# A change to a kernel

A Trainium2 kernel in raw Bass. Each change is traced through the code before it is run; then its result is given, and at the end why.

## The inputs

From the reference program:

~~~python
kernel_name = 'mk_conv_attn_hybrid_d4_conv_nchw512_r4_acbb0f'
~~~

The reference program's inputs, by name, type and shape:

~~~text
x: float32 [16, 128, 16, 16]
L0_conv_conv_w: float32 [32, 128, 1, 1]
L0_conv_conv_b: float32 [32]
L0_conv_conv_k_w: float32 [1, 2, 1, 1]
L0_conv_conv_k_b: float32 [1]
L0_conv_conv_k2_w: float32 [1, 2, 1, 1]
L0_conv_conv_k2_b: float32 [1]
L0_conv_conv_kernel_w: float32 [25, 1, 1, 1]
L0_conv_conv_kernel_b: float32 [25]
L0_conv_conv_kernel2_w: float32 [9, 1, 1, 1]
L0_conv_conv_kernel2_b: float32 [9]
L0_conv_adap_bias: float32 [32]
L0_conv_atrous_bias: float32 [32]
L0_conv_fuse_w: float32 [128, 64, 1, 1]
L0_conv_fuse_b: float32 [128]
L2_attn_Wq: float32 [128, 128]
L2_attn_bq: float32 [128]
L2_attn_Wk: float32 [128, 128]
L2_attn_bk: float32 [128]
L2_attn_Wv: float32 [128, 128]
L2_attn_bv: float32 [128]
L2_attn_Wo: float32 [128, 128]
L2_attn_bo: float32 [128]
L2_ffn_router_w: float32 [8, 128]
L2_ffn_w_gate: float32 [8, 128, 256]
L2_ffn_w_up: float32 [8, 128, 256]
L2_ffn_w_down: float32 [8, 256, 128]
L3_attn_Wq: float32 [128, 128]
L3_attn_Wkv: float32 [256, 128]
L3_ffn_Wg: float32 [128, 8]
L3_ffn_W: float32 [8, 128, 512]
L3_ffn_V: float32 [8, 128, 512]
L3_ffn_W2: float32 [8, 512, 128]
~~~

## The kernel

This version passes the check below. Parts that the changes do not touch are left out, as marked.

~~~python
from contextlib import ExitStack
import concourse.bass as bass
from concourse import mybir
F32 = mybir.dt.float32
F32R = mybir.dt.float32r
U32 = mybir.dt.uint32
I32 = mybir.dt.int32
ALU = mybir.AluOpType
ACT = mybir.ActivationFunctionType
AX_X = mybir.AxisListType.X
P = 128
N, C, H, W = 16, 128, 16, 16
PIX = H * W
TOK = N * PIX
TILES = TOK // P
GN_GROUP = C // 32
CM = 32
QUADS = P // CM
KS = 5
TAP_TILES = 9
# ... lines 21 to 25 left out
    def __init__(self, eng, sem, base=0):
        self.eng, self.sem, self.n = eng, sem, base
# ... lines 28 to 31 left out
class Kit:
    used = []
    def __init__(self, nc, ctx):
        self.nc, self.ctx = nc, ctx
    def sb(self, name, shape, dt=F32):
        return self.ctx.enter_context(self.nc.sbuf_tensor(name, shape, dt))
    def sem(self, name):
        s = self.ctx.enter_context(self.nc.semaphore(name))
        Kit.used.append(s)
        return s
class Step:
    def __init__(self, i, c, width):
        self.i, self.c, self.width = i, c, width
    def __add__(self, d):
        return Step(self.i, self.c + d, self.width)
    @property
    def n(self):
        return self.width * self.i + self.c
    @property
    def round(self):
        return self.i + self.c // self.width
    @property
    def b(self):
        return self.c % 2
    @property
    def b4(self):
        return self.c % 4
    @property
    def reuses(self):
        return not (isinstance(self.i, int) and self.c < self.width)
def pipeline(eng, stages, items, width=4):
    lags = [lag for lag, _ in stages]
    start, end = max(lags) + width, items - 1 + min(lags)
    rounds = (end - start) // width
    def step(at, known=None):
        for lag, body in stages:
            item = None if known is None else known - lag
            if item is None or 0 <= item < items:
# ... lines 70 to 78 stand in the diff
    numbers = sorted(s.num for s in Kit.used)
# ... lines 80 to 88 left out
def variances(nc, step, stats, tmp, out, count):
    step(nc.vector.tensor_tensor(tmp, stats[:, :, 1], stats[:, :, 4], ALU.subtract))
# ... lines 91 to 97 stand in the diff
    with ExitStack() as ctx:
        k = Kit(nc, ctx)
        xn = top.T[:].rearrange("p t c -> p (t c)")
        cw = k.sb("cw", [P, P])
        cb = k.sb("cb", [P, 1])
        fuse = k.sb("fuse", [P, P])
        ab = k.sb("ab", [2 * CM, 1])
        fb = k.sb("fb", [P, 1])
        taps = k.sb("taps", [P, 4, TAP_TILES])
        scal = k.sb("scal", [P, 6])
        gavg = top.gavg
        stats = k.sb("stats", [P, N, 6])
# ... lines 110 to 117 left out
        counts = k.sb("counts", [P, 2, TAP_TILES])
# ... lines 119 to 124 stand in the diff
        x_in = [k.sem(f"x_in{i}") for i in range(4)]
        w_in, taps_in = k.sem("w_in"), k.sem("taps_in")
        pool_chain, dve_chain = k.sem("pool_chain_a"), k.sem("dve_chain_a")
        consts_ready, pads_ready, own_ready = k.sem("consts_ready"), k.sem("pads_ready"), k.sem("own_rd")
        mean_ready, mean_ps, var_ready, var_ps = (k.sem(s) for s in ("mean_rd", "mean_ps", "var_rd", "var_ps"))
        std_ready, xn_ready = k.sem("std_ready"), k.sem("xn_ready")
        pooled_ready, g_ps, g_ready, bias_ps = (k.sem(s) for s in ("pooled_rd", "g_ps", "g_rd", "bias_ps"))
        feat_ps, feat_act, shift_ready, gk_ready = (k.sem(s) for s in ("feat_ps", "feat_act", "shift_rd", "gk_rd"))
        w_ready, conv_ps, y_ready, out_ps, out_read = (
            k.sem(s) for s in ("w_rd", "conv_ps", "y_rd", "out_ps", "out_read"))
# ... lines 135 to 140 stand in the diff
        block = ctx.enter_context(nc.Block(no_gpsimd_drain=True))
        @block.sync
        def _(sp):
            for i in range(4):
                sp.dma_start(X[:, i * (TOK // 4):(i + 1) * (TOK // 4)],
                             x_dram[:, i * (TOK // 4):(i + 1) * (TOK // 4)]).then_inc(x_in[i], 16)
            for dst, src in ((cw, cw_dram), (cb, cb_dram), (fuse, fuse_dram), (ab, ab_dram), (fb, fb_dram)):
# ... lines 148 to 153 stand in the diff
            step(nc.gpsimd.memset(top.ident[:], 1.0))
            step(nc.gpsimd.affine_select(out=top.ident[:], in_=top.ident[:], compare_op=ALU.is_equal, fill=0.0,
# ... lines 156 to 159 left out
                                         pattern=[[-GN_GROUP, P // GN_GROUP], [0, GN_GROUP]], channel_multiplier=1))
# ... lines 161 to 166 stand in the diff
            act.wait_ge(std_ready, 1)
            nc.scalar.activation(top.rstd[:], VAR, ACT.Sqrt, bias=top.eps5[:]).then_inc(std_ready, 1)
            act.wait_ge(shift_ready, 1)
# ... lines 170 to 196 left out
        def _(pe):
# ... lines 198 to 233 left out
            def fused(pair):
                pe.wait_ge(y_ready, pair + 1)
                if pair >= 2:
                    pe.wait_ge(out_read, pair - 1)
                for a in range(2):
# ... lines 239 to 244 stand in the diff
            for pair in range(PAIRS):
                if pair + 1 < PAIRS:
                    features(pair + 1)
# ... lines 248 to 253 stand in the diff
            step = Chain(dve, dve_chain)
            nc.vector.memset(top.eps5[:], GN_EPS).then_inc(std_ready, 1)
# ... lines 256 to 323 left out
            def outputs(pair):
# ... lines 325 to 328 left out
                last.then_inc(out_read, 1)
                dve.wait_ge(out_read, pair + 1)
                for n in (2 * pair, 2 * pair + 1):
                    nc.vector.bn_stats(top.gn_stats[:, n, :], X[:, image(n)])
            stationary(0)
            for pair in range(PAIRS):
                if pair + 1 < PAIRS:
# ... lines 336 to 341 stand in the diff
# ... lines 342 to 353 left out
        mean_ready, mean_ps, var_ready, var_ps, std_ready, norm_ready = (
            k.sem(s) for s in ("b_mean_rd", "b_mean_ps", "b_var_rd", "b_var_ps", "b_std_rd", "b_norm_rd"))
        pad_ready, rows_half, rows_ready, mid_ready, tok_ps, tok_ready = (
            k.sem(s) for s in ("pad_rd", "rows_half", "rows_rd", "mid_rd", "tok_ps", "tok_rd"))
        MEAN, VAR = ps[:, 4, 0:N], ps[:, 4, N:2 * N]
        image = lambda n: X[:, bass.ds(n * PIX, PIX)]
        block = ctx.enter_context(nc.Block(no_gpsimd_drain=True))
# ... lines 361 to 396 left out
            def transpose(at, first, last):
                pe.wait_ge(mid_ready, at.n + 1)
                pe.wait_ge(tok_ready, at.n + 1)
                for half in range(2):
                    o = ps[:, at.b4, half * P:(half + 1) * P]
                    row = half * P
                    nc.tensor.matmul(o, rows[:, at.b4, row:row + P], top.ident[:], start=True, stop=False)
                    nc.tensor.matmul(o, rows[:, at.b4, row + 2 * W:row + 2 * W + P], top.ident[:], start=False,
                                     stop=False)
                    ins = nc.tensor.matmul(o, mid[:, at.b4, row:row + P], top.ident[:], start=False, stop=True)
                ins.then_inc(tok_ps, 1)
# ... lines 408 to 436 left out
def keep_warm(nc, top, products, bank, rhs=None):
# ... lines 438 to 440 left out
def prepare_norm(nc, top, block, k, tag):
    chain, var_ready, std_ready, norm_ready = (
        k.sem(f"{tag}_{s}") for s in ("ln_chain", "ln_var_rd", "ln_std_rd", "ln_rd"))
    tmp = k.sb(f"{tag}_ln_tmp", [P, TILES])
# ... lines 445 to 457 stand in the diff
    eng.sem_inc(passed, 1)
def image_loop(eng, body):
# ... lines 460 to 464 left out
class AttentionWeights:
# ... lines 466 to 473 stand in the diff
        self.bo = k.sb("bo", [P, 2, P])
        self.loaded = k.sem("attention_weights_in")
# ... lines 476 to 482 stand in the diff
def softmax_attention(nc, top, weights):
    T, ps, ident = top.T, top.ps, top.ident
    NH, HD = 8, 16
    HG = 4
    SCALE = HD ** -0.5
    ROW_MAX = HD
    with ExitStack() as ctx:
        k = Kit(nc, ctx)
        wq, wk, wv, wo = weights.wq, weights.wk, weights.wv, weights.wo
        bq, bk, bv, bo = weights.bq, weights.bk, weights.bv, weights.bo
# ... lines 493 to 497 left out
        xn = k.sb("xn_c", [P, 2, 2, C])
        xT = k.sb("xT_c", [P, 2, PIX])
# ... lines 500 to 509 left out
        prob = k.sb("prob", [P, NH, 2, PIX])
        heads_T = k.sb("heads_T", [P, 2, PIX])
# ... lines 512 to 519 stand in the diff
            k.sem(f"c_{s}") for s in ("q_rd", "k_rd", "q_low_rd", "qa_rd", "ka_rd", "kl_rd", "kb_rd", "v_rd"))
        max_ps, max_ready, maxT_ps, qb_ready, score_ps, prob_ready = (
            k.sem(f"c_{s}") for s in ("max_ps", "max_rd", "maxT_ps", "qb_rd", "score_ps", "prob_rd"))
        pv_ps, headsT_ready, heads_ps, inv_ready, heads_ready, att_ps, att_ready, out_ps, bo_added, tok_ready = (
            k.sem(f"c_{s}") for s in ("pv_ps", "headsT_rd", "heads_ps", "inv_rd", "heads_rd", "att_ps", "att_rd",
                                      "out_ps", "bo_added", "tok_rd"))
        Q = ps[:, 4, :].rearrange("p (g t) -> p g t", g=2)
        MAXT = Q
# ... lines 528 to 537 stand in the diff
# ... lines 538 to 544 left out
        def image_exists(known, ahead):
            return known is None or 0 <= known + ahead < N
        def images_up_to(n, known):
# ... lines 548 to 553 stand in the diff
            pool.wait_ge(masks_ready, 1)
# ... lines 555 to 584 left out
        def _(act):
# ... lines 586 to 603 left out
            def values(m, b, first=False):
                act.wait_ge(v_ps, m + 1)
# ... lines 606 to 612 stand in the diff
                    act.wait_ge(pv_ps, 2 * n - 1 + h // HG)
                nc.scalar.activation(prob[:, h].rearrange("p t q -> p (t q)"), ps[:, h % 2, :], ACT.Exp,
                                     scale=SCALE).then_inc(prob_ready, 1)
# ... lines 616 to 653 left out
        def _(pe):
            pe.wait_ge(w_in, 9 * 16)
            def transpose(m, b, first=False):
                pe.wait_ge(xn_ready, m + 1)
                if not first:
                    pe.wait_ge(v_ready, m)
                for t in range(2):
                    last = nc.tensor.transpose(XT[:, t * P:(t + 1) * P], xn[:, b, t, :], ident[:])
                last.then_inc(xT_ps, 1)
# ... lines 663 to 671 left out
            def project_k(m, b, first=False):
                if not first:
                    pe.wait_ge(k_ready, m)
                for g in range(2):
                    last = nc.tensor.matmul(K[:, g], wk[:, g, :], xT[:, b, :], start=True, stop=True)
                last.then_inc(k_ps, 1)
# ... lines 678 to 684 stand in the diff
# ... lines 685 to 746 left out
# ... lines 747 to 753 stand in the diff
                await_max_banks(m, h, True)
                for t in range(2):
# ... lines 756 to 761 stand in the diff
# ... lines 762 to 811 left out
        def _(dve):
# ... lines 813 to 842 left out
            def normalise(n):
# ... lines 844 to 847 left out
                nc.vector.tensor_tensor(heads[:].rearrange("p t (h d) -> p (t h) d", d=HD), h[:, :, 1:1 + HD],
                                        inv[:].unsqueeze(2).broadcast_to([P, 2 * NH, HD]),
                                        ALU.mult).then_inc(heads_ready, 1)
# ... lines 851 to 858 stand in the diff
            normed(0, 0, True)
# ... lines 860 to 899 left out
        last = nc.vector.bn_stats(top.ln_stats[:, bass.ds(t, 1), :].rearrange("p a s -> p (a s)"),
                                  top.T[:, bass.ds(t, 1), :].rearrange("p a c -> p (a c)"))
# ... lines 902 to 906 left out
class Moe:
    E, TOP = 8, 2
    SLOT_TILES = (TOP * TOK + E * (P - 1)) // P
    def __init__(self, nc, k, hidden, tag, tables):
# ... lines 911 to 916 left out
        self.xn_dram = nc.dram_tensor(f"{tag}_normed", [TOK, C], F32, kind="Internal").ap()
        rows = P * self.SLOT_TILES if self.by_slot else TOK * self.TOP
        self.y_dram = nc.dram_tensor(f"{tag}_results", [rows, C], F32, kind="Internal").ap()
# ... lines 920 to 926 left out
class WeightSplit:
    WIDTH = 512
    def __init__(self, nc, k, moe, w_in_dram):
        self.nc, self.moe, self.dram = nc, moe, w_in_dram
        self.per_expert = 2 * moe.F // self.WIDTH
        self.pieces = moe.E * self.per_expert
        self.raw = k.sb(f"{moe.tag}_raw", [P, 2, self.WIDTH])
        self.loaded = [k.sem(f"{moe.tag}_raw_in{b}") for b in range(2)]
        self.high_ready, self.low_ready = k.sem(f"{moe.tag}_w_high_rd"), k.sem(f"{moe.tag}_w_low_rd")
    def piece(self, w, i):
        e, c = divmod(i, self.per_expert)
        return w[:, e, c * self.WIDTH:(c + 1) * self.WIDTH]
    def load(self, sp, i):
        if i >= 2:
            sp.wait_ge(self.low_ready, i - 1)
        sp.dma_start(self.raw[:, i % 2, :], self.piece(self.dram, i)).then_inc(self.loaded[i % 2], 16)
    def high_on_scalar(self, act, i):
        act.wait_ge(self.loaded[i % 2], 16 * (i // 2 + 1))
        self.nc.scalar.activation(self.piece(self.moe.w_high, i), self.raw[:, i % 2, :],
                                  ACT.Copy).then_inc(self.high_ready, 1)
    def high_on_pool(self, pool, i):
        pool.wait_ge(self.loaded[i % 2], 16 * (i // 2 + 1))
        self.nc.gpsimd.tensor_copy(self.piece(self.moe.w_high, i), self.raw[:, i % 2, :]).then_inc(self.high_ready, 1)
    def low(self, eng, vector, i):
        eng.wait_ge(self.high_ready, i + 1)
        vector.tensor_tensor(self.piece(self.moe.w_low, i), self.raw[:, i % 2, :], self.piece(self.moe.w_high, i),
                             ALU.subtract).then_inc(self.low_ready, 1)
def linear_attention(nc, top, wq_dram, wkv_dram, first):
    T, ps, ident = top.T, top.ps, top.ident
    NH, HD = 8, 16
# ... lines 957 to 959 left out
    with ExitStack() as ctx:
# ... lines 961 to 969 left out
        xn = k.sb("e_xn", [P, 2, 2, C])
        xT = k.sb("e_xT", [P, 2, PIX])
# ... lines 972 to 978 left out
# ... lines 979 to 984 stand in the diff
        first_added, combined, stats_ready, var_ready, log_ready, rstd_ready, shift_ready = (
            k.sem(f"e_{s}") for s in ("first_added", "combined", "stats_rd", "var_rd", "log_rd", "rstd_rd", "shift_rd"))
        xn_ready, xT_ps, xT_ready, q_ps, kv_ps, q_parts, kv_parts, qf_ready, kf_ready = (
            k.sem(f"e_{s}") for s in ("xn_rd", "xT_ps", "xT_rd", "q_ps", "kv_ps", "q_parts", "kv_parts",
# ... lines 989 to 999 stand in the diff
            sp.dma_start(wq[:], wq_dram).then_inc(w_in, 16)
            sp.dma_start(wkv[:], wkv_dram).then_inc(w_in, 16)
# ... lines 1002 to 1027 left out
        def _(act):
# ... lines 1029 to 1051 left out
            def parts(at, first, last):
# ... lines 1053 to 1058 left out
                act.wait_ge(sum_ps, at.n + 1)
# ... lines 1060 to 1066 stand in the diff
            pe.sem_inc(xT_ps, 2)
            pe.sem_inc(sum_ps, 2)
            pe.sem_inc(out_ps, 2)
            def transpose(at, first, last):
                pe.wait_ge(xn_ready, at.n + 1)
                pe.wait_ge(q_parts, at.n + 1)
                for t in range(2):
                    ins = nc.tensor.transpose(XT(at.b)[:, t * P:(t + 1) * P], xn[:, at.b, t, :], ident[:])
                ins.then_inc(xT_ps, 1)
# ... lines 1076 to 1088 left out
                ins.then_inc(sum_ps, 1)
            def output(at, first, last):
                pe.wait_ge(sum_ready, at.n + 3)
                pe.wait_ge(heads_ready, at.n + 1)
                for t in range(2):
# ... lines 1094 to 1100 stand in the diff
                dve.sem_inc(s, 1)
# ... lines 1102 to 1160 left out
            def statistics(at, first_item, last):
                dve.wait_ge(tok_ready, at.n + 3)
# ... lines 1163 to 1169 stand in the diff
    GROUP = 4
    NEVER = 4.0 * TOK
    def group_loop(eng, body):
        groups = TILES // GROUP
# ... lines 1174 to 1179 left out
    with ExitStack() as ctx:
# ... lines 1181 to 1190 stand in the diff
        both = sb("both", [P, TILES, E])
        best = sb("best", [P, 2, TILES])
        rank = sb("rank", [P, TILES])
# ... lines 1194 to 1211 left out
        before = sb("before", [P, P])
# ... lines 1213 to 1216 left out
        found = sb("found", [P, 2, SLOT_TILES])
# ... lines 1218 to 1226 stand in the diff
        PLACE = ps[:, 4, 0:TILES * E]
# ... lines 1228 to 1249 stand in the diff
            nc.gpsimd.iota(multiples[:], pattern=[[P, TILES]], base=0, channel_multiplier=0, **whole)
            nc.gpsimd.iota(number[:], pattern=[[1, TILES]], base=1, channel_multiplier=TILES, **whole)
            nc.gpsimd.memset(ones[:], 1.0)
# ... lines 1253 to 1258 stand in the diff
                    split.low(pool, nc.gpsimd, i)
# ... lines 1260 to 1283 stand in the diff
            def columns(g, b, first, last):
                act.wait_ge(tile_ready, g + 1)
                act.wait_ge(table_ps, g + 1)
                for t in range(GROUP):
                    ins = nc.scalar.activation(column[:, b, t], tile_hot[:, b, t], ACT.Copy,
                                               scale=number[:, bass.ds(g * GROUP + t, 1)])
                ins.then_inc(column_ready, 1)
            group_loop(act, columns)
# ... lines 1292 to 1319 stand in the diff
# ... lines 1320 to 1333 left out
# ... lines 1334 to 1353 stand in the diff
                step(nc.vector.tensor_tensor(same[:], same[:], by_expert(descending[:]), ALU.mult))
                step(nc.vector.tensor_reduce(rank[:], same[:], AX_X, ALU.max))
# ... lines 1356 to 1363 stand in the diff
            src, shift = total[:], 1
            for i in range(5):
                dst = scan[:, i % 2]
# ... lines 1367 to 1423 left out
def experts(nc, top, moe, split=None, out=None):
    ps, ident = top.ps, top.ident
# ... lines 1426 to 1430 left out
    with ExitStack() as ctx:
        k = Kit(nc, ctx)
        sb = lambda name, shape, dt=F32: k.sb(f"{tag}_{name}", shape, dt)
        sem = lambda *names: [k.sem(f"{tag}_{s}") for s in names]
        xg = sb("xg", [P, 4, C])
        xT = sb("x_high", [P, 2, P], F32R)
# ... lines 1437 to 1442 left out
        STEP = TILES // PARTS
# ... lines 1444 to 1451 left out
        xT_ps, x_high_ready, x_ready, gu_ps, silu_ready, h_ready, h_ps, hT_ready, y_ps, y_ready = sem(
            "xT_ps", "x_high_rd", "x_rd", "gu_ps", "silu_rd", "h_rd", "h_ps", "hT_rd", "y_ps", "y_rd")
# ... lines 1454 to 1460 left out
        block = ctx.enter_context(nc.Block(no_gpsimd_drain=True))
# ... lines 1462 to 1658 left out
class Top:
    def __init__(self, nc, ctx):
        k = Kit(nc, ctx)
        self.X = k.sb("X", [P, TOK])
        self.T = k.sb("T", [P, TILES, C])
        self.ps = ctx.enter_context(nc.psum_tensor("ps", [P, 8, 512], F32))
        self.ident = k.sb("ident", [P, P])
        self.pool_scratch = k.sb("pool_scratch", [P, 1])
        self.gavg = k.sb("gavg", [P, P])
        self.eps5 = k.sb("eps5", [P, 1])
# ... lines 1669 to 1671 left out
# ... lines 1672 to 1677 stand in the diff
    idx1 = np.zeros((TAP_TILES, QUADS), np.int64)
# ... lines 1679 to 1689 left out
    fuse = i["L0_conv_fuse_w"].reshape(C, 2 * CM).T
    out = {
        "x": i["x"].transpose(1, 0, 2, 3).reshape(C, TOK),
        "cw": np.tile(i["L0_conv_conv_w"].reshape(CM, C).T, (1, QUADS)),
        "cb": np.tile(i["L0_conv_conv_b"].reshape(CM, 1), (QUADS, 1)),
        "fuse": np.tile(fuse, (2, 1)),
# ... lines 1696 to 1711 left out
    out |= {
# ... lines 1713 to 1716 left out
        "bq": as_partitions(heads_apart(i["L2_attn_bq"][None], 0, 2)),
# ... lines 1718 to 1723 stand in the diff
# ... lines 1724 to 1732 left out
def program(nc, d, out):
# ... lines 1734 to 1740 stand in the diff
                sp, *[d[n] for n in ("wq", "wk", "wv", "wo", "bq", "bk", "bv", "bo")]))
# ... lines 1742 to 1744 left out
        second = Moe(nc, Kit(nc, ctx), 512, "f", None)
        with ExitStack() as layer:
            k = Kit(nc, layer)
# ... lines 1748 to 1760 stand in the diff
# ... lines 1761 to 1770 left out
~~~

## The check

Each version is built for the chip and then run in the instruction-level simulator with its race detector on. The run must end, and the outputs must be finite and agree with the reference within bounds. A version can fail by a data race, a semaphore race, a deadlock, NaN or inf, wrong values, a read of memory that it has not written, or a refusal by the build. The simulator fills memory that was never written with NaN and refuses most reads of bytes that still belong to an earlier tile.

## Change 1, to the kernel above

~~~diff
--- before.py
+++ after.py
@@ -70,9 +70,10 @@
                 body(at + -lag, item == 0, item == items - 1)
     for s in range(min(lags), start):
         step(Step(0, s, width), s)
-    with eng.Fori(0, rounds) as i:
-        for c in range(width):
-            step(Step(i, start + c, width))
+    if rounds > 0:
+        with eng.Fori(0, rounds) as i:
+            for c in range(width):
+                step(Step(i, start + c, width))
     for s in range(start + width * rounds, items + max(lags)):
         step(Step(0, s, width), s)
 def clear_semaphores(nc):
@@ -91,7 +92,8 @@
     step(nc.vector.scalar_tensor_tensor(tmp, tmp, 0.25, tmp, ALU.mult, ALU.mult))
     step(nc.vector.tensor_tensor(out, stats[:, :, 2], stats[:, :, 5], ALU.add))
     return nc.vector.scalar_tensor_tensor(out, out, 1.0 / count, tmp, ALU.mult, ALU.add)
-def adaptive_conv(nc, top, x_dram, cw_dram, cb_dram, fuse_dram, ab_dram, fb_dram, taps_dram, scal_dram):
+def adaptive_conv(nc, top, x_dram, cw_dram, cb_dram, fuse_dram, ab_dram, fb_dram, taps_dram, scal_dram,
+                  router_drams, wo_T_dram, bo_dram):
     X, ps = top.X, top.ps
     PAIRS = N // 2
     GRID = H + KS - 1
@@ -119,6 +121,13 @@
         gk = k.sb("gk", [P, 2, N, TAP_TILES])
         cbias = k.sb("cbias", [P, 1])
         own = k.sb("own_channel", [P, CM])
+        raw_routers = k.sb("raw_routers", [P, 2, Moe.E])
+        wo_T = k.sb("wo_T", [P, P])
+        bo = k.sb("bo_column", [P, 1])
+        bo_wide = k.sb("bo_wide", [P, P])
+        average = k.sb("average", [P, P])
+        router_in, average_ready, bo_ready, centre_ps, centred, fold_ps, folded = (
+            k.sem(s) for s in ("router_in", "average_rd", "bo_rd", "centre_ps", "centred", "fold_ps", "folded"))
         wdiag = k.sb("wdiag", [P, 2, 2, TAP_TILES, 2, CM])
         fmap = k.sb("fmap", [P, 2, 2, GRID * GRID])
         y = k.sb("y_conv", [P, 2, PIX])
@@ -135,6 +144,8 @@
         FEAT = lambda a: ps[:, a, 0:GRID * GRID]
         Y = lambda pair: ps[:, 2 + pair % 2, 0:PIX]
         OUT = lambda pair, a: ps[:, 4 + 2 * (pair % 2) + a, 0:PIX]
+        CENTRE = ps[:, 7, PIX:PIX + 2 * Moe.E]
+        FOLD = ps[:, 7, PIX + 2 * Moe.E:PIX + 4 * Moe.E]
         MEAN, VAR = ps[:, 4, 0:N], ps[:, 4, N:2 * N]
         G, BIAS = ps[:, 5, 0:N], ps[:, 5, N:N + 1]
         image = lambda n: slice(n * PIX, (n + 1) * PIX)
@@ -148,6 +159,10 @@
                 sp.dma_start(dst[:], src).then_inc(w_in, 16)
             sp.dma_start(taps[:], taps_dram).then_inc(taps_in, 16)
             sp.dma_start(scal[:], scal_dram.partition_broadcast(P)).then_inc(taps_in, 16)
+            for i in range(2):
+                sp.dma_start(raw_routers[:, i, :], router_drams[i]).then_inc(router_in, 16)
+            sp.dma_start(wo_T[:], wo_T_dram).then_inc(router_in, 16)
+            sp.dma_start(bo[:], bo_dram).then_inc(router_in, 16)
         @block.gpsimd
         def _(pool):
             step = Chain(pool, pool_chain)
@@ -161,6 +176,10 @@
             nc.gpsimd.affine_select(out=gv, in_=gv, compare_op=ALU.is_ge, fill=0.0, base=GN_GROUP - 1,
                                     pattern=[[GN_GROUP, P // GN_GROUP], [0, GN_GROUP]],
                                     channel_multiplier=-1).then_inc(consts_ready, 1)
+            nc.gpsimd.memset(average[:], 1.0 / C).then_inc(average_ready, 1)
+            step(nc.gpsimd.memset(bo_wide[:], 1.0))
+            pool.wait_ge(router_in, 4 * 16)
+            nc.gpsimd.tensor_scalar(bo_wide[:], bo_wide[:], bo[:], None, ALU.mult).then_inc(bo_ready, 1)
         @block.scalar
         def _(act):
             act.wait_ge(var_ps, 1)
@@ -239,6 +258,17 @@
                     rows = slice(2 * CM * a, 2 * CM * (a + 1))
                     last = nc.tensor.matmul(OUT(pair, a), fuse[rows, :], y[rows, pair % 2, :], start=True, stop=True)
                 last.then_inc(out_ps, 1)
+            def centre_routers():
+                pe.wait_ge(router_in, 4 * 16)
+                pe.wait_ge(average_ready, 1)
+                nc.tensor.matmul(CENTRE, average[:], raw_routers[:].rearrange("p l e -> p (l e)"),
+                                 start=True, stop=True).then_inc(centre_ps, 1)
+            def fold_routers():
+                pe.wait_ge(centred, 1)
+                pe.wait_ge(bo_ready, 1)
+                nc.tensor.matmul(FOLD[:, 0:Moe.E], wo_T[:], top.routers[:, 0, :], start=True, stop=True)
+                nc.tensor.matmul(FOLD[:, Moe.E:], bo_wide[:], top.routers[:, 0, :], start=True,
+                                 stop=True).then_inc(fold_ps, 1)
             pe.wait_ge(pads_ready, 1)
             features(0)
             keep_warm(nc, top, 3, 7, xn)
@@ -248,6 +278,10 @@
                 if pair >= 1:
                     fused(pair - 1)
                 convolve(pair)
+                if pair == 1:
+                    centre_routers()
+                if pair == 3:
+                    fold_routers()
             fused(PAIRS - 1)
         @block.vector
         def _(dve):
@@ -336,6 +370,15 @@
                     stationary(pair + 1)
                 if pair >= 1:
                     outputs(pair - 1)
+                if pair == 2:
+                    dve.wait_ge(centre_ps, 1)
+                    nc.vector.tensor_tensor(top.routers[:].rearrange("p l e -> p (l e)"),
+                                            raw_routers[:].rearrange("p l e -> p (l e)"), CENTRE,
+                                            ALU.subtract).then_inc(centred, 1)
+                if pair == 4:
+                    dve.wait_ge(fold_ps, 1)
+                    nc.vector.tensor_copy(top.wo_router[:], FOLD[:, 0:Moe.E])
+                    nc.vector.tensor_copy(top.bo_router[:], FOLD[:, Moe.E:]).then_inc(folded, 1)
             outputs(PAIRS - 1)
 def box_conv(nc, top, load_next):
     X, T, ps = top.X, top.T, top.ps
@@ -445,13 +488,13 @@
     def on_vector(dve):
         step = Chain(dve, chain)
         step(channel_means(nc, step, top.ln_stats, top.ln_mean[:]))
-        variances(nc, step, top.ln_stats, tmp[:], top.ln_rstd[:], C).then_inc(var_ready, 1)
+        variances(nc, step, top.ln_stats, tmp[:], top.ln_std[:], C).then_inc(var_ready, 1)
         dve.wait_ge(std_ready, 1)
-        nc.vector.reciprocal(top.ln_rstd[:], top.ln_rstd[:]).then_inc(norm_ready, 1)
+        nc.vector.reciprocal(top.ln_rstd[:], top.ln_std[:]).then_inc(norm_ready, 1)
         dve.wait_ge(norm_ready, 1)
     def on_scalar(act):
         act.wait_ge(var_ready, 1)
-        nc.scalar.activation(top.ln_rstd[:], top.ln_rstd[:], ACT.Sqrt, bias=top.eps5[:]).then_inc(std_ready, 1)
+        nc.scalar.activation(top.ln_std[:], top.ln_std[:], ACT.Sqrt, bias=top.eps5[:]).then_inc(std_ready, 1)
     return on_vector, on_scalar
 def wait_apart(eng, sem, value, passed):
     eng.wait_ge(sem, value)
@@ -466,8 +509,8 @@
     def __init__(self, k):
         self.wq = k.sb("wq", [P, 2, P])
         self.wk = k.sb("wk", [P, 2, P])
-        self.wv = k.sb("wv", [P, P])
-        self.wo = k.sb("wo", [P, P])
+        self.wv = k.sb("wv", [P, C + Moe.E])
+        self.wo = k.sb("wo", [P, C + Moe.E])
         self.bq = k.sb("bq", [P, 2])
         self.bk = k.sb("bk", [P, 2])
         self.bv = k.sb("bv", [P, 1])
@@ -476,7 +519,9 @@
     def load(self, sp, wq, wk, wv, wo, bq, bk, bv, bo):
         for dst, src in ((self.wq, wq), (self.wk, wk)):
             sp.dma_start(dst[:].rearrange("p g c -> p (g c)"), src).then_inc(self.loaded, 16)
-        for dst, src in ((self.wv, wv), (self.wo, wo), (self.bq, bq), (self.bk, bk), (self.bv, bv)):
+        for dst, src in ((self.wv, wv), (self.wo, wo)):
+            sp.dma_start(dst[:, 0:C], src).then_inc(self.loaded, 16)
+        for dst, src in ((self.bq, bq), (self.bk, bk), (self.bv, bv)):
             sp.dma_start(dst[:], src).then_inc(self.loaded, 16)
         for t in range(2):
             sp.dma_start(self.bo[:, t, :], bo.partition_broadcast(P)).then_inc(self.loaded, 16)
@@ -512,8 +557,8 @@
         inv = k.sb("inv", [P, 2 * NH])
         heads = k.sb("heads", [P, 2, P])
         att = k.sb("att", [P, PIX])
-        masks_ready, chain, chain2, zeros_ready, passed_pool = (
-            k.sem(f"c_{s}") for s in ("masks", "chain", "chain2", "zeros", "passed_pool"))
+        masks_ready, chain, chain2, zeros_ready, passed_pool, routers_in = (
+            k.sem(f"c_{s}") for s in ("masks", "chain", "chain2", "zeros", "passed_pool", "routers_in"))
         xn_ready, xT_ps, xT_ready, q_ps, k_ps, v_ps = (
             k.sem(f"c_{s}") for s in ("xn_rd", "xT_ps", "xT_rd", "q_ps", "k_ps", "v_ps"))
         q_ready, k_ready, q_low_ready, qa_ready, ka_ready, kl_ready, kb_ready, v_ready = (
@@ -528,10 +573,11 @@
         K = ps[:, 5, :].rearrange("p (g t) -> p g t", g=2)
         PV = ps[:, 6, :].rearrange("p (g t) -> p g t", g=2)
         HEADS = ps[:, 6, :].rearrange("p (t g c) -> p t g c", t=2, g=2)
+        VW = C + Moe.E
         ATT = ps[:, 6, 0:PIX]
-        OUT = ps[:, 6, PIX:2 * PIX]
+        OUT = ps[:, 6, 512 - 2 * VW:512].rearrange("p (t c) -> p t c", t=2)
         XT = ps[:, 7, 0:PIX]
-        V = ps[:, 7, PIX:2 * PIX]
+        V = ps[:, 7, 512 - 2 * VW:512].rearrange("p (t c) -> p t c", t=2)
         block = ctx.enter_context(nc.Block(no_gpsimd_drain=True))
         norm_on_vector, norm_on_scalar = prepare_norm(nc, top, block, k, "c")
         def periods(eng, body):
@@ -548,6 +594,8 @@
             return n if known is None else min(n, N)
         @block.gpsimd
         def _(pool):
+            nc.gpsimd.tensor_copy(wv[:, C:], top.routers[:, 0, :])
+            nc.gpsimd.tensor_copy(wo[:, C:], top.wo_router[:]).then_inc(routers_in, 1)
             nc.gpsimd.memset(vaug[:, 1], 0.0).then_inc(chain2, 1)
             pool.wait_ge(chain2, 1)
             nc.gpsimd.memset(vaug[:, 1, :, :, 0:1], 1.0).then_inc(zeros_ready, 1)
@@ -606,7 +654,12 @@
                 if not first:
                     act.wait_ge(pv_ps, 2 * m - 2)
                 nc.scalar.activation(vaug[:, b, :, :, 1:1 + HD],
-                                     V.rearrange("p (t h d) -> p t h d", t=2, d=HD), ACT.Copy).then_inc(v_ready, 1)
+                                     V[:, :, 0:C].rearrange("p t (h d) -> p t h d", d=HD), ACT.Copy)
+                for t in range(2):
+                    tile = bass.ds(2 * m + t, 1)
+                    last = nc.scalar.activation(top.logits_in[:, tile, :].rearrange("p t e -> p (t e)"), V[:, t, C:],
+                                                ACT.Copy, scale=top.ln_std[:, tile])
+                last.then_inc(v_ready, 1)
             def exps(n, h, known):
                 act.wait_ge(score_ps, NH * n + h + 1)
                 if known != 0:
@@ -678,7 +731,7 @@
             def project_v(m, b):
                 pe.wait_ge(xT_ready, m + 1)
                 for t in range(2):
-                    last = nc.tensor.matmul(V[:, t * P:(t + 1) * P], xT[:, b, t * P:(t + 1) * P], wv[:],
+                    last = nc.tensor.matmul(V[:, t, :], xT[:, b, t * P:(t + 1) * P], wv[:],
                                             start=True, stop=True)
                 last.then_inc(v_ps, 1)
             def await_max_banks(m, h, first=False):
@@ -747,7 +800,7 @@
             def output(n):
                 pe.wait_ge(att_ready, n + 1)
                 for t in range(2):
-                    last = nc.tensor.matmul(OUT[:, t * C:(t + 1) * C], att[:, t * P:(t + 1) * P], wo[:],
+                    last = nc.tensor.matmul(OUT[:, t, :], att[:, t * P:(t + 1) * P], wo[:],
                                             start=True, stop=True)
                 last.then_inc(out_ps, 1)
             def two_maxima(m, b, h):
@@ -756,6 +809,7 @@
                     for a in range(2):
                         max_scores(m, b, h + a, t)
             keep_warm(nc, top, 4, 6)
+            pe.wait_ge(routers_in, 1)
             transpose(0, 0, True)
             project_q(0, 0, True)
             project_k(0, 0, True)
@@ -851,8 +905,10 @@
             def add_output(n):
                 dve.wait_ge(out_ps, n + 1)
                 dve.wait_ge(bo_added, n + 1)
-                t = T[:, bass.ds(2 * n, 2), :].rearrange("p t c -> p (t c)")
-                nc.vector.tensor_tensor(t, OUT, t, ALU.add).then_inc(tok_ready, 1)
+                tiles = bass.ds(2 * n, 2)
+                nc.vector.tensor_tensor(T[:, tiles, :], OUT[:, :, 0:C], T[:, tiles, :], ALU.add)
+                nc.vector.tensor_tensor(top.logits[:, tiles, :], OUT[:, :, C:], top.logits_in[:, tiles, :],
+                                        ALU.add).then_inc(tok_ready, 1)
             def statistics(n):
                 dve.wait_ge(tok_ready, n + 1)
                 token_statistics(nc, top, n)
@@ -979,6 +1035,7 @@
         kv = k.sb("e_kv", [P, 2, AW])
         inv = k.sb("e_inv", [P, 2, 2, NH])
         heads = k.sb("e_heads", [P, 2, 2, C])
+        tT = k.sb("e_tT", [P, 2, PIX])
         w_in, chain_pool, own_ready, ones_ready = (
             k.sem(f"e_{s}") for s in ("w_in", "chain_pool", "own_rd", "ones_rd"))
         gathered = [k.sem(f"e_gathered{b}") for b in range(4)]
@@ -989,11 +1046,15 @@
                                       "qf_rd", "kf_rd"))
         sum_ps, sum_ready, out_ps, inv_ready, heads_ready, tok_ready = (
             k.sem(f"e_{s}") for s in ("sum_ps", "sum_rd", "out_ps", "inv_rd", "heads_rd", "tok_rd"))
+        tT_ps, tT_ready, logit_ps, logit_ready = (
+            k.sem(f"e_{s}") for s in ("tT_ps", "tT_rd", "logit_ps", "logit_rd"))
         XT = lambda b: ps[:, 4 * b, 0:PIX]
         Q = lambda b: ps[:, 4 * b, PIX:2 * PIX]
         KV = lambda b: ps[:, 4 * b + 1, :].rearrange("p (t w c) -> p t w c", t=2, w=2)
         SUM = lambda b: ps[:, 4 * b + 2, 0:AW]
+        TT = lambda b: ps[:, 4 * b + 2, PIX:2 * PIX]
         OUT = lambda b: ps[:, 4 * b + 3, 0:2 * AW].rearrange("p (t c) -> p t c", t=2)
+        LOGITS = lambda b: ps[:, 4 * b + 3, 512 - 2 * Moe.E:512]
         block = ctx.enter_context(nc.Block(no_gpsimd_drain=True))
         @block.sync
         def _(sp):
@@ -1060,7 +1121,17 @@
                 nc.scalar.activation(k_exp[:], KV(at.b)[:, :, 0, :], ACT.Exp)
                 nc.scalar.activation(k_pos[:], KV(at.b)[:, :, 0, :], ACT.Relu)
                 nc.scalar.activation(v[:, at.b, :, 0:C], KV(at.b)[:, :, 1, :], ACT.Copy).then_inc(kv_parts, 1)
-            pipeline(act, [(-1, transposed), (0, parts), (-2, normed), (-3, rstds)], N, 4)
+            act.sem_inc(logit_ps, 2)
+            def tokens_transposed(at, first, last):
+                act.wait_ge(tT_ps, at.n + 1)
+                act.wait_ge(logit_ps, at.n + 1)
+                nc.scalar.activation(tT[:, at.b, :], TT(at.b), ACT.Copy).then_inc(tT_ready, 1)
+            def logits(at, first, last):
+                act.wait_ge(logit_ps, at.n + 3)
+                nc.scalar.activation(top.logits[:, bass.ds(2 * at.n, 2), :].rearrange("p t e -> p (t e)"),
+                                     LOGITS(at.b), ACT.Copy).then_inc(logit_ready, 1)
+            pipeline(act, [(-1, transposed), (0, parts), (-2, normed), (-3, rstds), (5, logits),
+                           (4, tokens_transposed)], N, 2)
         @block.tensor
         def _(pe):
             pe.wait_ge(w_in, 2 * 16)
@@ -1094,7 +1165,24 @@
                     ins = nc.tensor.matmul(OUT(at.b)[:, t, :], q[:, at.b, t * P:(t + 1) * P], kv[:, at.b, :],
                                            start=True, stop=True)
                 ins.then_inc(out_ps, 1)
-            pipeline(pe, [(-1, transpose), (0, project), (2, output), (1, sum_tokens)], N, 2)
+            pe.sem_inc(tT_ready, 2)
+            pe.sem_inc(logit_ready, 2)
+            def transpose_tokens(at, first, last):
+                pe.wait_ge(tok_ready, at.n + 3)
+                pe.wait_ge(tT_ready, at.n + 1)
+                for t in range(2):
+                    ins = nc.tensor.transpose(TT(at.b)[:, t * P:(t + 1) * P],
+                                              T[:, bass.ds(2 * at.n + t, 1), :].rearrange("p t c -> p (t c)"), ident[:])
+                ins.then_inc(tT_ps, 1)
+            def token_logits(at, first, last):
+                pe.wait_ge(tT_ready, at.n + 3)
+                pe.wait_ge(logit_ready, at.n + 1)
+                for t in range(2):
+                    ins = nc.tensor.matmul(LOGITS(at.b)[:, t * Moe.E:(t + 1) * Moe.E], tT[:, at.b, t * P:(t + 1) * P],
+                                           top.routers[:, 1, :], start=True, stop=True)
+                ins.then_inc(logit_ps, 1)
+            pipeline(pe, [(4, transpose_tokens), (-1, transpose), (0, project), (2, output), (5, token_logits),
+                          (1, sum_tokens)], N, 2)
         @block.vector
         def _(dve):
             for s in (qf_ready, kf_ready):
@@ -1163,7 +1251,7 @@
                 token_statistics(nc, top, at.n)
             pipeline(dve, [(-2, shifts), (0, features), (1, sums), (-3, combine_first), (-3, moments),
                            (2, normalise), (3, add_tokens), (3, statistics)], N, 4)
-def route(nc, top, moe, router_dram, w_out_dram, split=None):
+def route(nc, top, moe, w_out_dram, split=None, constant=None):
     T, ps, ident = top.T, top.ps, top.ident
     E, SLOT_TILES = moe.E, moe.SLOT_TILES
     TABLE = SLOT_TILES + SLOT_TILES % 2
@@ -1181,10 +1269,10 @@
         k = Kit(nc, ctx)
         sb = lambda name, shape, dt=F32: k.sb(f"{tag}_{name}", shape, dt)
         sem = lambda *names: [k.sem(f"{tag}_{s}") for s in names]
-        router = sb("router", [P, E])
+        logits = top.logits
         xn = top.X[:].rearrange("p (t c) -> p t c", c=C)
-        xT = sb("xT", [P, 2, GROUP * P])
-        logits = sb("logits", [P, TILES, E])
+        ln_shift = sb("ln_shift", [P, TILES])
+        moment = sb("moment", [P, 2, TILES])
         rest = sb("rest", [P, TILES, E])
         same = sb("same", [P, TILES, E])
         chosen = sb("chosen", [P, 2, TILES, E])
@@ -1218,9 +1306,9 @@
         token = sb("token", [P, SLOT_TILES])
         empty = sb("empty", [P, SLOT_TILES])
         target = sb("target", [P, SLOT_TILES])
-        router_in, xn_stored, chain, chain_pool, consts_ready = sem(
-            "router_in", "xn_stored", "chain", "chain_pool", "consts_rd")
-        xn_ready, xT_ps, xT_ready, logit_ps, logit_ready = sem("xn_rd", "xT_ps", "xT_rd", "logit_ps", "logit_rd")
+        xn_stored, chain, chain_pool, consts_ready = sem("xn_stored", "chain", "chain_pool", "consts_rd")
+        var_ready, std_ready, rstd_ready, shift_ready = sem("ln_var_rd", "ln_std_rd", "ln_rstd_rd", "ln_shift_rd")
+        xn_even, xn_odd = sem("xn_even", "xn_odd")
         gap_ready, ratio_ready, both_ready, count_ps, row_ready, table_ps = sem(
             "gap_rd", "ratio_rd", "both_rd", "count_ps", "row_rd", "table_ps")
         part_ready, tile_ready, column_ready = sem("part_rd", "tile_rd", "column_rd")
@@ -1228,22 +1316,30 @@
         TOTAL = ps[:, 4, TILES * E:2 * TILES * E]
         FOUND = ps[:, 5:7, 0:TABLE]
         block = ctx.enter_context(nc.Block(no_gpsimd_drain=True))
-        norm_on_vector, norm_on_scalar = prepare_norm(nc, top, block, k, tag)
         @block.sync
         def _(sp):
-            sp.dma_start(router[:], router_dram).then_inc(router_in, 16)
-            groups = moe.xn_dram.rearrange("(p g t) c -> g p t c", p=P, t=GROUP)
-            for g in range(TILES // GROUP):
-                sp.wait_ge(xn_ready, g + 1)
-                sp.dma_start(groups[g], xn[:, g * GROUP:(g + 1) * GROUP, :]).then_inc(xn_stored, 16)
             sp.dma_start(moe.w_out[:], w_out_dram).then_inc(moe.weights_in, 16)
             if split is not None:
                 for i in range(split.pieces):
                     split.load(sp, i)
+            groups = moe.xn_dram.rearrange("(p g t) c -> g p t c", p=P, t=GROUP)
+            for g in range(TILES // GROUP):
+                sp.wait_ge((xn_even, xn_odd)[g % 2], g // 2 + 1)
+                sp.dma_start(groups[g], xn[:, g * GROUP:(g + 1) * GROUP, :]).then_inc(xn_stored, 16)
             sp.wait_ge(xn_stored, 16 * (TILES // GROUP))
         @block.gpsimd
         def _(pool):
             step = Chain(pool, chain_pool)
+            stats = top.ln_stats
+            difference, spread = moment[:, 0, :], moment[:, 1, :]
+            nc.gpsimd.tensor_tensor(spread, stats[:, :, 2], stats[:, :, 5], ALU.add)
+            nc.gpsimd.tensor_tensor(top.ln_mean[:], stats[:, :, 1], stats[:, :, 4], ALU.add)
+            step(nc.gpsimd.tensor_tensor(difference, stats[:, :, 1], stats[:, :, 4], ALU.subtract))
+            nc.gpsimd.tensor_scalar(spread, spread, 1.0 / C, None, ALU.mult)
+            nc.gpsimd.tensor_scalar(difference, difference, 0.5, None, ALU.mult)
+            step(nc.gpsimd.tensor_scalar(top.ln_mean[:], top.ln_mean[:], 0.5, None, ALU.mult))
+            step(nc.gpsimd.tensor_tensor(difference, difference, difference, ALU.mult))
+            nc.gpsimd.tensor_tensor(top.ln_std[:], spread, difference, ALU.add).then_inc(var_ready, 1)
             whole = dict(allow_small_or_imprecise_dtypes=True)
             nc.gpsimd.iota(up_to[:], pattern=[[1, P]], base=0, channel_multiplier=0, **whole)
             nc.gpsimd.iota(descending[:], pattern=[[-1, E]], base=E, channel_multiplier=0, **whole)
@@ -1253,6 +1349,12 @@
             step(nc.gpsimd.memset(before[:], 1.0))
             nc.gpsimd.affine_select(out=before[:], in_=before[:], compare_op=ALU.is_ge, fill=0.0, base=-1,
                                     pattern=[[1, P]], channel_multiplier=-1).then_inc(consts_ready, 1)
+            pool.wait_ge(rstd_ready, 1)
+            for g in range(1, TILES // GROUP, 2):
+                for t in range(g * GROUP, (g + 1) * GROUP):
+                    ins = nc.gpsimd.tensor_scalar(xn[:, t, :], T[:, t, :], top.ln_mean[:, t:t + 1],
+                                                  top.ln_rstd[:, t:t + 1], ALU.subtract, ALU.mult)
+                ins.then_inc(xn_odd, 1)
             if split is not None:
                 for i in range(split.pieces):
                     split.high_on_pool(pool, i)
@@ -1260,24 +1362,14 @@
                 pool.wait_ge(split.low_ready, split.pieces)
         @block.scalar
         def _(act):
-            norm_on_scalar(act)
-            act.sem_inc(logit_ready, 2)
-            def copy_group(g, b):
-                act.wait_ge(xT_ps, g + 1)
-                act.wait_ge(logit_ps, g + 1)
-                nc.scalar.activation(xT[:, b, :], ps[:, b, :], ACT.Copy).then_inc(xT_ready, 1)
-            def copy_logits(g, b):
-                act.wait_ge(logit_ps, g + 3)
-                nc.scalar.activation(logits[:, bass.ds(g * GROUP, GROUP), :].rearrange("p t e -> p (t e)"),
-                                     ps[:, 2 + b, 0:GROUP * E], ACT.Copy).then_inc(logit_ready, 1)
-            copy_group(0, 0)
-            with act.Fori(0, TILES // GROUP // 2 - 1) as i:
-                for b in range(2):
-                    copy_group(2 * i + b + 1, 1 - b)
-                    copy_logits(2 * i + b, b)
-            copy_group(TILES // GROUP - 1, 1)
-            copy_logits(TILES // GROUP - 2, 0)
-            copy_logits(TILES // GROUP - 1, 1)
+            act.wait_ge(var_ready, 1)
+            nc.scalar.activation(top.ln_std[:], top.ln_std[:], ACT.Sqrt, bias=top.eps5[:]).then_inc(std_ready, 1)
+            act.wait_ge(shift_ready, 1)
+            for g in range(0, TILES // GROUP, 2):
+                for t in range(g * GROUP, (g + 1) * GROUP):
+                    ins = nc.scalar.activation(xn[:, t, :], T[:, t, :], ACT.Identity, bias=ln_shift[:, t:t + 1],
+                                               scale=top.ln_rstd[:, t:t + 1])
+                ins.then_inc(xn_even, 1)
             act.wait_ge(gap_ready, 1)
             nc.scalar.activation(ratio[:], rank[:], ACT.Exp).then_inc(ratio_ready, 1)
             act.sem_inc(column_ready, 2)
@@ -1292,28 +1384,6 @@
         @block.tensor
         def _(pe):
             keep_warm(nc, top, 3, 7)
-            pe.wait_ge(router_in, 16)
-            pe.sem_inc(logit_ps, 2)
-            pe.sem_inc(xT_ready, 2)
-            def transpose_group(g):
-                pe.wait_ge(xn_ready, g + 1)
-                pe.wait_ge(xT_ready, g + 1)
-                for t in range(GROUP):
-                    last = nc.tensor.transpose(ps[:, g % 2, t * P:(t + 1) * P], xn[:, g * GROUP + t, :], ident[:])
-                last.then_inc(xT_ps, 1)
-            def logits_group(g):
-                b = g % 2
-                pe.wait_ge(xT_ready, g + 3)
-                pe.wait_ge(logit_ready, g + 1)
-                for t in range(GROUP):
-                    last = nc.tensor.matmul(ps[:, 2 + b, t * E:(t + 1) * E], xT[:, b, t * P:(t + 1) * P],
-                                            router[:], start=True, stop=True)
-                last.then_inc(logit_ps, 1)
-            transpose_group(0)
-            for g in range(TILES // GROUP):
-                if g + 1 < TILES // GROUP:
-                    transpose_group(g + 1)
-                logits_group(g)
             pe.wait_ge(consts_ready, 1)
             pe.wait_ge(both_ready, 1)
             m = both[:].rearrange("p t e -> p (t e)")
@@ -1334,20 +1404,11 @@
         @block.vector
         def _(dve):
             step = Chain(dve, chain)
-            norm_on_vector(dve)
-            with dve.Fori(0, 2) as i:
-                for t in range(TILES // 2):
-                    tile = i * (TILES // 2) + t
-                    ins = nc.vector.tensor_scalar(
-                        xn[:, bass.ds(tile, 1), :].rearrange("p t c -> p (t c)"),
-                        T[:, bass.ds(tile, 1), :].rearrange("p t c -> p (t c)"),
-                        top.ln_mean[:, bass.ds(tile, 1)], top.ln_rstd[:, bass.ds(tile, 1)], ALU.subtract, ALU.mult)
-                    if t % GROUP == GROUP - 1:
-                        ins.then_inc(xn_ready, 1)
             dve.wait_ge(consts_ready, 1)
-            dve.wait_ge(logit_ready, TILES // GROUP + 2)
             by_tile = lambda ap: ap.unsqueeze(2).broadcast_to([P, TILES, E])
             by_expert = lambda ap: ap.unsqueeze(1).broadcast_to([P, TILES, E])
+            if constant is not None:
+                step(nc.vector.tensor_tensor(logits[:], logits[:], by_expert(constant[:]), ALU.add))
             for c, left in enumerate((logits, rest)):
                 step(nc.vector.tensor_reduce(best[:, c], left[:], AX_X, ALU.max))
                 step(nc.vector.tensor_tensor(same[:], left[:], by_tile(best[:, c]), ALU.is_equal))
@@ -1356,8 +1417,14 @@
                 step(nc.vector.tensor_tensor(chosen[:, c], by_expert(descending[:]), by_tile(rank[:]), ALU.is_equal))
                 if c == 0:
                     step(nc.vector.scalar_tensor_tensor(rest[:], chosen[:, 0], -1e30, logits[:], ALU.mult, ALU.add))
+                    dve.wait_ge(std_ready, 1)
+                    nc.vector.reciprocal(top.ln_rstd[:], top.ln_std[:]).then_inc(rstd_ready, 1)
+                    dve.wait_ge(rstd_ready, 1)
+                    nc.vector.scalar_tensor_tensor(ln_shift[:], top.ln_mean[:], -1.0, top.ln_rstd[:], ALU.mult,
+                                                   ALU.mult).then_inc(shift_ready, 1)
             nc.vector.tensor_tensor(both[:], chosen[:, 0], chosen[:, 1], ALU.add).then_inc(both_ready, 1)
-            nc.vector.tensor_tensor(rank[:], best[:, 1], best[:, 0], ALU.subtract).then_inc(gap_ready, 1)
+            step(nc.vector.tensor_tensor(rank[:], best[:, 1], best[:, 0], ALU.subtract))
+            nc.vector.tensor_tensor(rank[:], rank[:], top.ln_rstd[:], ALU.mult).then_inc(gap_ready, 1)
             dve.wait_ge(count_ps, 1)
             flat = lambda ap: ap.rearrange("p t e -> p (t e)")
             step(nc.vector.tensor_copy(flat(total[:]), TOTAL))
@@ -1672,6 +1739,12 @@
         self.ln_stats = k.sb("ln_stats", [P, TILES, 6])
         self.ln_mean = k.sb("ln_mean", [P, TILES])
         self.ln_rstd = k.sb("ln_rstd", [P, TILES])
+        self.ln_std = k.sb("ln_std", [P, TILES])
+        self.routers = k.sb("routers", [P, 2, Moe.E])
+        self.wo_router = k.sb("wo_router", [P, Moe.E])
+        self.bo_router = k.sb("bo_router", [P, Moe.E])
+        self.logits_in = k.sb("logits_in", [P, TILES, Moe.E])
+        self.logits = k.sb("logits", [P, TILES, Moe.E])
 def layouts(i):
     import numpy as np
     i = {k: np.asarray(v) for k, v in i.items()}
@@ -1718,6 +1791,8 @@
         "bk": as_partitions(heads_apart(i["L2_attn_bk"][None], 0, 2)),
         "bv": i["L2_attn_bv"][:, None],
         "bo": i["L2_attn_bo"],
+        "bo_column": i["L2_attn_bo"][:, None],
+        "wo_T": i["L2_attn_Wo"].T,
         "lin_wq": i["L3_attn_Wq"].T,
         "lin_wkv": i["L3_attn_Wkv"].T,
     }
@@ -1734,7 +1809,8 @@
     Kit.used.clear()
     with ExitStack() as ctx:
         top = Top(nc, ctx)
-        adaptive_conv(nc, top, *[d[n] for n in ("x", "cw", "cb", "fuse", "ab", "fb", "taps", "scal")])
+        adaptive_conv(nc, top, *[d[n] for n in ("x", "cw", "cb", "fuse", "ab", "fb", "taps", "scal")],
+                      (d["d_router"], d["f_router"]), d["wo_T"], d["bo_column"])
         with ExitStack() as attention:
             weights = AttentionWeights(Kit(nc, attention))
             box_conv(nc, top, lambda sp: weights.load(
@@ -1748,13 +1824,13 @@
             first = Moe(nc, k, 256, "d", first_tables)
             first.allocate_lists(k)
             with ExitStack() as routing:
-                route(nc, top, first, d["d_router"], d["d_out"], WeightSplit(nc, Kit(nc, routing), first, d["d_in"]))
+                route(nc, top, first, d["d_out"], WeightSplit(nc, Kit(nc, routing), first, d["d_in"]), top.bo_router)
             with ExitStack() as running:
                 experts(nc, top, first, WeightSplit(nc, Kit(nc, running), second, d["f_in"]))
         linear_attention(nc, top, d["lin_wq"], d["lin_wkv"], first)
         with ExitStack() as layer:
             second.allocate_lists(Kit(nc, layer))
-            route(nc, top, second, d["f_router"], d["f_out"])
+            route(nc, top, second, d["f_out"])
             experts(nc, top, second, out=out)
 def kernel(**inputs):
     import concourse.bacc as _bacc
~~~

### Trace

1. The diff in order.
- `pipeline`: guards `Fori` with `rounds > 0`.
- `adaptive_conv`: new buffers; CENTRE and FOLD at PSUM bank 7, columns 256-271 and 272-287; semaphores `router_in` to `folded`; PE work at pairs 1 and 3, DVE work at pairs 2 and 4.
- `prepare_norm`: the deviation moves to `ln_std`.
- Attention: `wv` and `wo` widen to 136 columns; V (bank 7) and OUT (bank 6) take columns 240-511; `logits_in` and `logits` are written.
- Linear attention: TT joins SUM in bank 4b+2; LOGITS joins OUT in bank 4b+3 at columns 496-511; the scalar pipeline goes to width 2.
- `route`: router matmuls go; normalisation is split over Pool and ACT.
- `Top`, `layouts`, `program`: new tensors and arguments.

2. Pipeline counts. ACT lags are -3 to 5 with width 2: start 7, end 12, rounds 2, tail from 11. PE lags -1 to 5: start 7, end 14, rounds 3. DVE: start 7, end 12, width 4, rounds 1. All 16 items are covered. `b` stays right at width 2. Whether a left-out ACT stage uses `b4` cannot be told.

3. Router centring. `router_in` reaches 64 after four DMAs, and PE and Pool wait for 64. DVE reads `raw_routers` after `centre_ps`, which follows PE's wait. `average` is covered by `average_ready`, `bo_wide` by `bo_ready`. The difference has one PSUM input and writes SBUF, which is legal on VectorE.

4. Bank 7 around CENTRE. OUT(pair, 1) for odd pairs is also bank 7. The matmul at pair 1 precedes `fused(1)`. DVE at pair 2 runs `outputs(1)`, then reads CENTRE. Can `fused(3)` overlap it? That is at PE pair 4, after `fold_routers`, whose `pe.wait_ge(centred, 1)` holds PE until the read is done. Closed. `first_mm` clears bits, not data, by the Trainium skill's PSUM page, so CENTRE's values survive `fused(1)`.

5. Bank 7 around FOLD. DVE at pair 4 runs `stationary(5)`, `outputs(3)`, then two copies out of FOLD ending in `.then_inc(folded, 1)`. `outputs(3)` raises `out_read` to 4 before its `bn_stats` and before those copies. The next bank 7 write is `fused(5)` at PE pair 6: it waits `y_ready` 6 and `out_read >= 4`. Does anything else hold PE? The printed PE order is `convolve(5)`, needing `stationary(5)`, already issued before `outputs(3)`; then `features(7)`; then `fused(5)`. `stationary(6)`, which follows the FOLD copies, serves `convolve(6)`, after `fused(5)`. No printed line waits on `folded`. So PE's write of bank 7 columns 0-255 and DVE's read of columns 272-287 share a bank and all quadrants without a printed order. Left-out lines make `y_ready`, so timing is not settled there.

6. Attention. V's copies in ACT, including the two `logits_in` copies, precede `v_ready`, now on the last of them, and `transpose` waits `v_ready`. V columns 240-511 overlap XT columns 0-255: `project_v` waits `xT_ready`, so XT has been read first. OUT overlaps ATT columns 240-255; `output` waits `att_ready`. `add_output` signals on its second read, so both reads of OUT are covered. `routers_in` covers both Pool copies. `logits_in` is V's columns from C on times `ln_std`, undoing the normalisation's division; `add_output` adds OUT's columns from C on to give `logits`, and `constant` restores `bo`.

7. Linear attention, bank 4b+2. At PE step s the order is transpose_tokens(s-4), transpose(s+1), project(s), output(s-2), token_logits(s-5), sum_tokens(s-1). TT(s-4) shares its bank with SUM(s-2). The wait `tok_ready >= n+3` means add_tokens(s-4), in DVE step s-1, where sums(s-2) comes earlier. Closed. ACT's read of TT(s-4) precedes sum_tokens(s) because token_logits(s-4) in step s+1 waits `tT_ready >= n+3`. Closed.

8. Bank 4b+3, writing LOGITS. LOGITS(s-5) shares with OUT(s-3), read by DVE normalise(s-3) in step s-1, before add_tokens(s-4), for which transpose_tokens has waited. Closed.

9. Bank 4b+3, reading LOGITS. ACT `logits(s-5)` reads after PE step s. At step s+1 PE runs output(s-1), same parity and so the same bank. What must ACT have finished? transpose_tokens(s-3) waits `tT_ready >= s-2`; less the initial 2 that is tT(s-5), ACT step s-1, last stage. That covers logits(s-6) only. transpose(s+2) needs q_parts(s) and normalised rows, and project(s+1) needs xT_ready(s+1): stages listed before `logits` in ACT step s. `output` itself prints `sum_ready >= n+3` and `heads_ready >= n+1`; DVE sums(s-1) depend on sum_tokens and features, not on logits. `logit_ready` is waited for only in `token_logits`, which stands after `output`. With s = 7, ACT reads LOGITS(2) from columns 496-511 of bank 3 while PE may write OUT(6) to bank 3. It recurs through the loop.

10. Weight of that. The Trainium skill's PSUM page says a TensorE write and a ScalarE or VectorE read of one bank and quadrant collide even at disjoint columns, without arbitration, and asks for a guard by bank. Distinct columns therefore do not close steps 5 and 9.

11. Semaphores there. `act.sem_inc(logit_ps, 2)` precedes ACT's first `tT_ready`, which PE's first `logit_ps` needs; `pe.sem_inc(tT_ready, 2)` precedes `tT_ps`. tT slot reuse waits `logit_ps >= n+1`, item n-2. No deadlock appears.

12. Route. Pool's moments give the same variance as `variances`, with steps between dependent operations. `std_ready`, `rstd_ready` and `shift_ready` cover `ln_std`, `ln_rstd` and `ln_shift`. Eight groups alternate `xn_even` and `xn_odd`, each counting 1 to 4. Argmax on unscaled logits is preserved since std is positive, and the gap is multiplied by `ln_rstd`. Removed PE work took its own waits with it. `logits` is complete from the earlier block.

13. Space: small tensors are added and a 4 KiB `xT` leaves `route`; no total can be formed.

14. Arithmetic and waits for data hold. What remains is unordered access to shared PSUM banks: LOGITS against OUT on repeated trips, and FOLD against `fused(5)`. The forecast is a bank conflict reported as a data race; the doubt is whether a left-out wait orders either pair.

Verdict before the run: it fails with a data race (chance of passing: 32 in 100).

### Result

The version was refused by the build.

~~~text
AssertionError: a register-held lhsT / LDWEIGHTS address is not supported with float32 operands
  line 1184, in _: pipeline(pe, [(4, transpose_tokens), (-1, transpose), (0, project), (2, output), (5, token_logits),
  line 76, in pipeline: step(Step(i, start + c, width))
  line 70, in step: body(at + -lag, item == 0, item == items - 1)
  line 1174, in transpose_tokens: ins = nc.tensor.transpose(TT(at.b)[:, t * P:(t + 1) * P],
~~~

## Trying a fix

The build refuses a float32 stationary operand whose address lies in a register. The frames run from the `pipeline(pe, ...)` call through `Step(i, start + c, width)`, the `Fori` step, to `nc.tensor.transpose` in `transpose_tokens`. There `at.n` holds the loop variable, so `T[:, bass.ds(2 * at.n + t, 1), :]` has a register-held start. The other printed stages of that pipeline choose their stationary operand by `at.b`, a Python integer. With width 2 the counts are start 7, end 14 and rounds 3, so a loop is emitted. The change's `transpose_tokens` line set this off. A repair that keeps that operand float32 and stationary must give it a fixed address. Width 8 makes start 13, end 14 and rounds 0, so every `at.n` is an integer; a staging copy would need a new buffer and semaphores. No other printed matmul shows the slip.

~~~diff
--- before.py
+++ after.py
@@ -1183,5 +1183,5 @@
                 ins.then_inc(logit_ps, 1)
             pipeline(pe, [(4, transpose_tokens), (-1, transpose), (0, project), (2, output), (5, token_logits),
-                          (1, sum_tokens)], N, 2)
+                          (1, sum_tokens)], N, 8)
         @block.vector
         def _(dve):
~~~

The first part covers steps -1 to 12 and the tail 13 to 20, each once; the guard `rounds > 0` emits no loop. Stage order, wait counts and `at.b` stay as they were, and the address becomes an integer. A left-out PE stage that uses `round` or `reuses` would see the new width. The larger risk is what the refusal hid: the shared PSUM banks of steps 5 and 9, the space total, and routing close to ties. Chance of passing: 56 in 100.

The patched version failed with a data race.

~~~text
PsumBankConflict: PSUM bank conflict (core 0): PE WRITE(ps) and the earlier DVE READ(ps) both use PSUM bank 7, partitions 0-31, and nothing orders them: the earlier instruction is DVE instruction #88 and engine PE is only synchronized with DVE instructions through #84. Two engines may not access one 2048-byte PSUM bank within the same 32-partition quadrant at the same time, reads included and whether or not their bytes overlap (here partitions 0-127 on DVE and 0-127 on PE): the bank is one single-ported RAM per partition and the hardware does not arbitrate. On trn2 the NEFF runs to completion and NRT reports TRAINIUM_NC_ERROR_TYPE_PSUM_COLLISION (NRT_EXEC_COMPLETED_WITH_ERR, code 1004), a colliding read can return corrupted data and a colliding Activation or DVE write is mostly dropped; measured for every pairing of a PE write, an Activation read or write and a DVE read or write in one block, clean across quadrants and across banks. Order the two with a semaphore wait, or put them on different banks. (neuron-cc's scheduler fences such pairs, in a pass concourse does not run; Tile ser
~~~

### A second try, on top of the first

The first fault is gone: the build passed, and the run now shows a bank conflict that it hid. The message is cut at its end. It names a PE write and a DVE read in bank 7, DVE instruction #88, with PE synchronized only through #84. Step 5 is likely the pair: after `out_read` reaches 4, `outputs(3)` issues two `bn_stats`, then two copies read FOLD, a count that fits 84 to 88. `fused(5)` waits for `out_read` 4 only and writes `OUT(5, 1)` in bank 7. The change placed FOLD there and raised `folded`, for which no printed line waits. PE must wait for it before `fused(5)`. Step 9 is the same slip: `output` of item m may write while ACT reads LOGITS of item m - 4. That read raises `logit_ready` to m - 1, which includes the initial 2.

~~~diff
--- before.py
+++ after.py
@@ -255,4 +255,6 @@
                 if pair >= 2:
                     pe.wait_ge(out_read, pair - 1)
+                if pair == 5:
+                    pe.wait_ge(folded, 1)
                 for a in range(2):
                     rows = slice(2 * CM * a, 2 * CM * (a + 1))
@@ -1161,4 +1163,6 @@
             def output(at, first, last):
                 pe.wait_ge(sum_ready, at.n + 3)
+                if at.n >= 4:
+                    pe.wait_ge(logit_ready, at.n - 1)
                 pe.wait_ge(heads_ready, at.n + 1)
                 for t in range(2):
~~~

Both waits order PE behind the reads in the shared banks. `folded` rises in DVE pair 4, which needs PE only up to pair 4, while `fused(5)` stands in pair 6. `logits` of item m - 4 stands in ACT step m + 1, one step before `output` of item m, so no printed cycle arises. `at.n` is an integer at width 8. Left-out waits, another shared bank and wrong values near routing ties remain the doubt. Chance of passing: 70 in 100.

The patched version passed the check.

The pass, obtained without a chip run, confirms that the patches suffice together; the `logit_ready` hunk was never tested alone. They cure both reported faults, giving up the tensor loop. That the pair of step 9 also lacked an order is inferred from the printed lines, with others left out. "PE must wait for it" is too strong: the message also allows "put them on different banks". That DVE pair 4 "needs PE only up to pair 4" guesses at left-out `stationary` lines.

## Why change 1 failed

The build's own message gives the deciding rule: no register-held stationary address with float32 operands. Before the change, the printed stages of this loop used `at.b`, and `transpose_group(g)` in `route` used a Python `range`.

The second rule is the Trainium skill's PSUM page: guard by bank and quadrant, not by address. Before the change, `out_read` covered `outputs`, whose bank 7 held no FOLD.

On a chip. The build refuses this version, so no program exists and nothing reaches a chip.

The trace in hindsight. Step 2 counted the tensor pipeline's three `Fori` rounds and concluded "All 16 items are covered". Step 7 followed the bank that `transpose_tokens` writes. Neither looked at its source operand, and legality of operands was checked only for the subtraction in step 3. It was assumed that a stage may index its input by `at.n` as freely as by `at.b`, although `Step.n`, `return self.width * self.i + self.c`, shows a register inside the loop.

Step 14's "What remains is unordered access to shared PSUM banks" was therefore false: an illegal operand remained as well. The verdict was right that the version fails, but the build stopped it before any race could show.

Once the address was fixed, the run reported a bank 7 conflict that fits the pair of step 5, so that finding was sound. The pair of step 9 was never reported by itself. The patched version orders it by the wait on `logit_ready`, at the distance step 9 found.

To carry over. When a stage is added to a rolled loop on the tensor engine, check whether the float32 operand taken as stationary, which includes a transpose's data, is sliced by the loop register or only by a Python integer.
